# A change to a kernel

A Trainium2 kernel in raw Bass. Each change is traced through the code before it is run; then its result is given, and at the end why.

## The inputs

The reference program's inputs, by name, type and shape:

~~~text
x: float32 [4, 512, 128]
ctx_1024: float32 [4, 32, 128]
mask_BxSxS2_bf1: bool [4, 512, 32]
mask_BxS2_bf1: bool [4, 32]
mask_BxS2_ff1: float32 [4, 32]
L0_xattn_qkv_w: float32 [384, 128]
L0_xattn_qkv_b: float32 [384]
L0_xattn_sa_out_w: float32 [128, 128]
L0_xattn_sa_out_b: float32 [128]
L0_xattn_in_proj_w: float32 [384, 128]
L0_xattn_in_proj_b: float32 [384]
L0_xattn_mha_out_w: float32 [128, 128]
L0_xattn_mha_out_b: float32 [128]
L0_xattn_lin1_w: float32 [512, 128]
L0_xattn_lin1_b: float32 [512]
L0_xattn_lin2_w: float32 [128, 512]
L0_xattn_lin2_b: float32 [128]
L0_xattn_ln1_g: float32 [128]
L0_xattn_ln1_b: float32 [128]
L0_xattn_ln2_g: float32 [128]
L0_xattn_ln2_b: float32 [128]
L0_xattn_ln3_g: float32 [128]
L0_xattn_ln3_b: float32 [128]
L0_ffn_w_switch: float32 [128, 8]
L0_ffn_b_switch: float32 [8]
L0_ffn_w1: float32 [8, 128, 512]
L0_ffn_b1: float32 [8, 512]
L0_ffn_w2: float32 [8, 512, 128]
L0_ffn_b2: float32 [8, 128]
L1_xattn_Wq: float32 [128, 128]
L1_xattn_Wkv: float32 [128, 256]
L1_xattn_Wo: float32 [128, 128]
L1_ffn_slot_query: float32 [1, 16, 128]
L1_ffn_d_Wq: float32 [128, 128]
L1_ffn_d_Wk: float32 [128, 128]
L1_ffn_d_Wv: float32 [128, 128]
L1_ffn_d_Wo: float32 [128, 128]
L1_ffn_d_bq: float32 [128]
L1_ffn_d_bk: float32 [128]
L1_ffn_d_bv: float32 [128]
L1_ffn_d_bo: float32 [128]
L1_ffn_c_Wq: float32 [128, 128]
L1_ffn_c_Wk: float32 [128, 128]
L1_ffn_c_Wv: float32 [128, 128]
L1_ffn_c_Wo: float32 [128, 128]
L1_ffn_c_bq: float32 [128]
L1_ffn_c_bk: float32 [128]
L1_ffn_c_bv: float32 [128]
L1_ffn_c_bo: float32 [128]
L1_ffn_e_ln_g: float32 [16, 128]
L1_ffn_e_ln_b: float32 [16, 128]
L1_ffn_e_W1: float32 [16, 128, 512]
L1_ffn_e_b1: float32 [16, 512]
L1_ffn_e_Wg: float32 [16, 128, 512]
L1_ffn_e_bg: float32 [16, 512]
L1_ffn_e_W2: float32 [16, 512, 128]
L1_ffn_e_b2: float32 [16, 128]
L2_xattn_Wq: float32 [64, 128]
L2_xattn_Wk: float32 [64, 128]
L2_xattn_Wv: float32 [64, 128]
L2_xattn_Wout: float32 [128, 64]
L2_ffn_w_g: float32 [128, 8]
L2_ffn_c_fc: float32 [8, 128, 512]
L2_ffn_c_proj: float32 [8, 512, 128]
L3_xattn_wq: float32 [128, 128]
L3_xattn_bq: float32 [128]
L3_xattn_wk: float32 [128, 128]
L3_xattn_bk: float32 [128]
L3_xattn_wv: float32 [128, 128]
L3_xattn_bv: float32 [128]
L3_xattn_wo: float32 [128, 128]
L3_xattn_bo: float32 [128]
L3_ffn_router_w: float32 [8, 128]
L3_ffn_w1: float32 [8, 128, 256]
L3_ffn_b1: float32 [8, 256]
L3_ffn_w2: float32 [8, 256, 128]
L3_ffn_b2: float32 [8, 128]
~~~

## The kernel

This version passes the check below. Parts that the changes do not touch are left out, as marked.

~~~python
from contextlib import ExitStack
import numpy as np
import concourse.bass as bass
from concourse import mybir
ALU = mybir.AluOpType
ACT = mybir.ActivationFunctionType
AX = mybir.AxisListType
F32 = mybir.dt.float32
BF16 = mybir.dt.bfloat16
F32R = mybir.dt.float32r
U8 = mybir.dt.uint8
U32 = mybir.dt.uint32
P = 128
B = 4
S = 512
D = 128
NK = 32
C = S // P
E = 8
# ... lines 20 to 22 left out
CAP0 = int(0.5 * B * S / E)
CAP2 = int(2 * 1.25 * B * S / E)
# ... lines 25 to 55 left out
SEQ0 = [("fuse",), ("stats", None, "x", "only"), ("turn", "in", D, None, None), ("out", "L0so"),
# ... lines 57 to 60 left out
        ("stats", "out", "r"), ("scale", "x3"), ("gain",), ("stats", "x3", "x", "also"),
        ("turn", "x", D, None, None), ("router", "wr0"),
        ("count", "m0"), ("invert",)]
SEQ1 = [("stats", "m0", "x", "only"), ("turn", "x", D, None, None), *folded("L1"),
        ("stats", "out2", "x"), ("scale", "xn"), ("turn", "xn", D, None, "CB"), ("project", "Dk"), ("values",),
        ("dscore", 0), ("dscore", 1), ("dnorm",), ("dturn",), ("daverage",)]
SEQ2 = [*attention("CB"), ("out", "CBo"),
        ("stats", "out", "x", "only"), ("turn", "x", D, None, None), *folded("L2"),
        ("stats", "out2", "x", "also"), ("turn", "x", D, None, None), ("router", "wr2"), ("count", "m2"), ("place", "m2"), ("turn", "xs", D, None, None)]
CHOICE = SEQ2.index(("router", "wr2"))
SEQ3 = [("sum",), ("stats", "m2", "x"), ("scale", "xn"), ("turn", "xn", D, None, "L3"), ("project", "L3q"), *attention("L3"),
        ("out", "L3o"), ("stats", "out", "x"), ("scale", "xn"), ("turn", "xn", D, None, None), ("router", "wr3"), ("gap",), ("first",)]
AHEAD = 2 * B
LEAD = 6
BUSY_TURN = (4, 5, 5, 4)
NORM_X3 = 4
# ... lines 77 to 83 stand in the diff
LAST_TURN = sum(q[0] == "turn" for q in SEQ0 + SEQ1 + SEQ2 + SEQ3) - 1
TURNS_TO_SLOTS = sum(q[0] == "turn" for q in SEQ0 + SEQ1)
ALL_TURNS = [q[1] for q in SEQ0 + SEQ1 + SEQ2 + SEQ3 if q[0] == "turn"]
MIX_TURN = {q[3:]: i for i, q in enumerate(ALL_TURNS) if q.startswith("mix")}
def tiles_of(k):
    return BY_TOKEN[ALL_TURNS[k][3:]] if ALL_TURNS[k].startswith("mix") else tuple(range(B))
def told(k):
    return sum(q not in ("x", "xs", "in") for q in ALL_TURNS[:k])
def turns(k, t):
    return sum(len(tiles_of(i)) for i in range(k)) + sum(i <= t for i in tiles_of(k))
def wavefront(make, seq, late=None, rising=None):
    stages = [make[name](*how) if name in make else None for name, *how in seq]
    for step in range(len(stages) + B - 1):
        order = list(reversed(range(B)))
        if late and 0 <= step - B + 1 < len(seq) and seq[step - B + 1][0] == late:
            order = order[1:] + order[:1]
# ... lines 100 to 148 left out
def constants():
# ... lines 150 to 157 left out
    out[:, slice(*CON_AT["tokid"])] = 2 * S * (np.arange(B * C) // C) + 2 * C * p[:, None] + np.arange(B * C) % C
# ... lines 159 to 177 left out
def build(nc, ins, out):
    ctx = ExitStack()
    with ctx:
# ... lines 181 to 191 left out
        xnR = under("xnR", [P, B, S])
        xn = sb("xn", [P, B * C, D])
        xTR = under("xTR", [P, B, S])
        xT = sb("xT", [P, B, S])
        qTR = under("qTR", [P, B, S])
        qT = sb("qT", [P, B, S])
        bigR = under("bigR", [P, 4, B, S])
        rank_hot = under("rank_hot", [P, B * C, P], BF16)
        big = sb("big", [P, 4, B, S])
# ... lines 201 to 230 left out
        kr = under("kr", [P, NL0])
        kr_w = sb("kr_w", [P, NL0])
# ... lines 233 to 245 left out
        rz = sb("rz", [P, S])
        ring_flat = ring[:, :, :].rearrange("p a b -> p (a b)")
        w3 = moe_w[:, 0:E // 2, :].rearrange("p a (c n) -> p (a c) n", c=2)
        w1_high = {"m2": ring_r[:, :, :].rearrange("p a b -> p (a b)")[:, 0:E * 512].rearrange("p (e n) -> p e n", e=E),
                   "m3": moe_r[:, E // 2:E // 2 + E // 4, :].rearrange("p a (c n) -> p (a c) n", c=4)}
        w1_low = {"m2": moe_r[:, :, 0:512],
# ... lines 252 to 264 left out
        kf_t = xT[:, 0, 0:2 * B * NK]
# ... lines 266 to 284 left out
        have = sb("have", [P, 2 * B * C])
# ... lines 286 to 322 left out
        row_d = nc.dram_tensor("row0", (B * S, D), F32, kind="Internal").ap()
        tok_d = {"m2": nc.dram_tensor("tok2", (E * CAP2, D + 1), F32, kind="Internal").ap()}
        res_d = {"m0": nc.dram_tensor("res0", (B * S, D), F32, kind="Internal").ap(),
                 "m2": nc.dram_tensor("res2", (2 * B * S, D), F32, kind="Internal").ap()}
# ... lines 327 to 335 left out
        ld_m2 = sem("ld_m2")
# ... lines 337 to 344 left out
        gy_mm, gy_sb = sem("gy_mm"), sem("gy_sb")
# ... lines 346 to 374 left out
        x_high, x_low, low_ready = sem("x_high"), sem("x_low"), sem("low_ready")
        o_var, o_rstd = sem("o_var"), sem("o_rstd")
        slot_mm, slot_rows, slot_zero, e_h, e_silu, ey_use = (
            sem(n) for n in ("slot_mm", "slot_rows", "slot_zero", "e_h", "e_silu", "ey_use"))
        def W(name):
            return sq[:, slice(*SQ_AT[name])]
        def V(name, i=0, n=None):
            lo, hi = COL_AT[name]
            return col[:, lo + i:lo + i + (n or 1)]
        def ROW(name):
            return row[:, slice(*ROW_AT[name])]
        def K(name):
            return con[:, slice(*CON_AT[name])]
        ident = K("ident")
        choosers = sq[:, SQ_AT["wr0"][0]:SQ_AT["wr2"][1]]
        def bc(ap, shape, axes):
# ... lines 391 to 398 stand in the diff
                "L2": vr[0:64, :, :].rearrange("p b (c k) -> p b c k", c=C)}
        keys_in = V("ctxT", 0, B * NK)
        block = ctx.enter_context(nc.Block())
        def by_expert(ap):
            return ap.rearrange("p (k m) -> p k m", m=QT)[:, :, 0:P].rearrange("p k (j c) -> p k j c", c=32)[:, :, :, 0:B]
        def slot_cols(ap, order):
            return ap.rearrange(f"p (j k b) -> p {order}", j=4, b=B)
        def slot_unit(j):
            i, at = j // 3 % SLOT_BUFS, slice(512 * (j % 3), 512 * (j % 3) + 512)
            if i < RING:
                return ring[:, i, at]
            if i < 2 * RING:
                return moe_w[:, :, :].rearrange("p a b -> p (a b)")[:, 1536 * (i - RING):1536 * (i - RING + 1)][:, at]
            if i == 2 * RING:
                return kv[:, at]
            return kr_w[:, at] if j % 3 < 2 else rz[:, :]
        EY_ALL = 2 * SE // 3 + QK
        PLACED = {"m0": dict(cap=CAP0, eg=2, ranks=1, whole=0), "m2": dict(cap=CAP2, eg=1, ranks=2, whole=1)}
        for a in PLACED.values():
            a["nb"] = a["cap"] // P
            a["n"] = E - a["whole"]
            a["steps"] = a["cap"] // P
            a["groups"] = a["n"] // a["eg"]
# ... lines 422 to 427 stand in the diff
            return big[:, 2:4, t, :].rearrange("p g (c n) -> p g c n", c=C)[:, :, c, :]
        def moe_load(sp, name, w, F, done):
            for e in range(E):
                sp.dma_start(w[:, e, 0:F], ins[name + "w1"][e]).then_inc(done, 16)
                sp.dma_start(w[:, e, F:2 * F].rearrange("p (c n) -> p c n", n=D),
                             ins[name + "w2"][e].rearrange("(c p) n -> p c n", p=P)).then_inc(done, 16)
        whole_low = kr[:, :].rearrange("p (a n) -> p a n", a=2)
        whole_y = xn
# ... lines 436 to 442 stand in the diff
        @block.sync
        def _(sp):
            for t in range(B):
                sp.dma_start(x[:, C * t:C * t + C, :], ins["x"][t].rearrange("(c p) d -> p c d", p=P)).then_inc(ld_x[t], 16)
            sp.dma_start(row[:, 0:ROW_1], ins["row"][:, 0:ROW_1].to_broadcast([P, ROW_1])).then_inc(ld_r0, 16)
            sp.dma_start(sq[:, SQ_AT["L0q"][0]:SQ_AT["L0o"][1]], ins["sq"][:, SQ_AT["L0q"][0]:SQ_AT["L0o"][1]]).then_inc(ld_w, 16)
            sp.dma_start(row[:, ROW_1:], ins["row"][:, ROW_1:].to_broadcast([P, ROW_N - ROW_1])).then_inc(ld_r, 16)
            sp.dma_start(neg_in, ins["neg"]).then_inc(ld_r, 16)
            sp.dma_start(sq[:, SQ_AT["L0o"][1]:], ins["sq"][:, SQ_AT["L0o"][1]:]).then_inc(ld_w2, 16)
            sp.dma_start(wout2[:, :], ins["wout2"]).then_inc(ld_w2, 16)
            moe_load(sp, "m0", moe_w, 512, ld_m0)
            sp.wait_ge(zeroed, 1)
            for name, a in PLACED.items():
                nb = E * a["nb"]
                if name == "m2":
                    sp.dma_start(tok_d[name].rearrange("(p b) d -> p b d", b=nb), bc(zero[:, :], [P, nb, D + 1], [1])).then_inc(cleared, 16)
# ... lines 459 to 478 left out
            def rows_away():
                for t in range(B):
                    sp.wait_ge(tok_act, 4 * ROW_SCALE + t + 1)
                    sp.dma_start(row_d[t * S:(t + 1) * S, :].rearrange("(c p) d -> p c d", p=P), xn[:, C * t:C * t + C, :]).then_inc(rows_eb_out, 16)
            def placed_traffic(name, k):
                a = PLACED[name]
                g0 = PLACED["m0"]["groups"]
                if name == "m2":
                    sp.wait_ge(sent, SENT)
                for g in range(a["groups"] if name == "m2" else 0):
                    if g >= 2:
                        sp.wait_ge(gT_s, g0 + g - 1)
                    rows = slice((a["whole"] + g) * a["gb"] * P, (a["whole"] + g + 1) * a["gb"] * P)
# ... lines 492 to 495 left out
                for t in range(B):
                    if name == "m0":
                        sp.dma_start(yg0[:, C * t:C * t + C, :], res_d[name][t * S:(t + 1) * S, :].rearrange("(c p) d -> p c d", p=P)).then_inc(back[t], 16)
                    else:
                        sp.dma_start(yg[:, t, :, :, :].rearrange("p k c d -> p (k c) d"),
                                     res_d[name][2 * t * S:2 * (t + 1) * S, :].rearrange("(p a) d -> p a d", p=P)).then_inc(back[t], 16)
            for q in range(RING):
                slot_load(q)
            rows_away()
            placed_traffic("m0", 0)
            for q in range(RING, SLOT_BUFS):
                slot_load(q)
            sp.wait_ge(att_ready, B)
            sp.dma_start(eb1, ins["eb1"]).then_inc(rows_eb_out, 16)
            sp.dma_start(ebg, ins["ebg"]).then_inc(rows_eb_out, 16)
            for q in range(SLOT_BUFS, SE):
                sp.wait_ge(ey_use, q - SLOT_BUFS + 1)
                slot_load(q)
# ... lines 514 to 519 stand in the diff
                sp.dma_start(out[t].rearrange("(c p) d -> p c d", p=P), x[:, C * t:C * t + C, :]).then_inc(rows_eb_out, 16)
            sp.wait_ge(rows_eb_out, EB_IN + 16 * B)
        @block.tensor
        def _(pe):
            mm = nc.tensor.matmul
            n = dict(turn=0, proj=0, smax=0, att=0, blk=0, g=0, h=0, normed=0, after_average=0, mix=0, raw=0)
            source = {"xn": xn, "xs": xs, "x": x, "in": x}
            wq = {"L0q": W("L0q"), "Dk": W("Dk"), "CBq": W("CBq"), "L3q": W("L3q")}
            wout = {"L0so": W("L0v"), "L0o": W("L0o"), "CBo": W("CBo"), "L3o": W("L3o")}
            wr = {k: W(k) for k in ("wr0", "wr2", "wr3")}
            def turn(src, width, affine, fold):
                k = n["turn"]
                n["turn"] += 1
                mixes = src.startswith("mix")
                n["raw"] += src == "x"
                tok, raw_k = told(k), n["raw"]
                normed = None if n["after_average"] or mixes or src in ("x", "in") else n["normed"] - 1
                n["after_average"] = 0
                def stage(t):
# ... lines 539 to 544 left out
                    elif src == "x":
                        pe.wait_ge(sum_ready, 4 * raw_k + t - 3)
                    elif src != "xs":
# ... lines 548 to 559 left out
            def project(name):
# ... lines 561 to 564 left out
                def stage(t):
                    pe.wait_ge(xT_ready, turns(k, t))
                    mm(ps[2 * t + 1][0:width, :], w, xT[:, t, :], start=True, stop=True).then_inc(proj_mm, 1)
                return stage
            def out_tokens(name):
# ... lines 570 to 573 left out
                def stage(t):
# ... lines 575 to 582 left out
                    for c in range(C):
                        last = mm(ps[2 * t + 1][:, cols(c)], xT[0:width, t, cols(c)], w, start=True, stop=True)
                    last.then_inc(out_mm, 1)
                return stage
            def up(f):
                k, blk = n["turn"] - 1, n["blk"]
                n["blk"] += 1
                def stage(t):
# ... lines 591 to 595 left out
                    mm(ps[2 * t + 1 - f % 2][:, :], W("L0l1")[:, cols(f)], xT[:, t, :], start=True, stop=True).then_inc(blk_mm[t], 1)
# ... lines 597 to 687 left out
            def fscore(name):
                k, R = n["turn"] - 1, ATT[name]["R"]
                n["smax"] += 1
                def stage(t):
                    pe.wait_ge(xT_ready, turns(k, t))
                    pe.wait_ge(f_sb, 3)
                    for q in range(C):
                        c = chunk_at(name, q)
                        last = mm(ps[2 * t + 1][:, R * q:R * (q + 1)], xT[:, t, cols(c)], KF[name][:, t, :], start=True, stop=True)
# ... lines 697 to 712 left out
            def router(name):
                k = n["turn"] - 1
                n["normed"] += name in ("wr0", "wr2")
                def stage(t):
# ... lines 717 to 719 left out
                    for c in range(C):
                        last = mm(ps[2 * t + 1][:, c * E:(c + 1) * E], xT[:, t, cols(c)], wr[name], start=True, stop=True)
                    last.then_inc(lg_mm, 1)
                return stage
            def values():
                k = n["turn"] - 1
                def stage(t):
                    pe.wait_ge(xT_ready, turns(k, t))
                    for c in range(C):
                        last = mm(ps[2 * t][:, cols(c)], xT[:, t, cols(c)], W("Dv"), start=True, stop=True)
# ... lines 730 to 762 left out
            def count(name):
                k = 0 if name == "m0" else 1
                def stage(t):
                    pe.wait_ge(oh_ready, 4 * k + t + 1)
                    if name == "m0" and t == 0:
# ... lines 768 to 794 left out
            def keys():
                def stage(t):
                    if t == 0:
                        pe.wait_ge(ld_w, 16)
                        pe.wait_ge(fused, 2)
                        mm(ps[6][:, P:P + 2 * E], rz[:, 0:P], choosers, start=True, stop=True)
# ... lines 801 to 845 left out
                last.then_inc(f_mm, 1)
            def count_second():
                nb = B * C
                for c in range(nb):
                    mm(ps[1][:, 0:(nb + 1) * E], ones[:, :], bc(oh[:, c, :], [P, nb + 1, E], [1]), start=c == 0, stop=False)
                pe.wait_ge(oh_ready, 2 * B + 1)
                o = ps[1][:, E:(nb + 1) * E]
                mm(o, tri[:, :], oh[:, nb:2 * nb, :].rearrange("p a b -> p (a b)"), start=False, stop=False)
                for c in range(nb - 1):
                    last = mm(o[:, (c + 1) * E:], ones[:, :], bc(oh[:, nb + c, :], [P, nb - 1 - c, E], [1]),
                              start=False, stop=c == nb - 2)
                last.then_inc(cum_mm, 1)
            def keep_busy(bank, times):
                for _ in range(times):
                    mm(bank[:, :], ones[:, :], bc(tri[:, :], [P, C, P], [1]), start=True, stop=True)
            def product(o, high, low, x_high_, x_low_):
# ... lines 862 to 868 stand in the diff
                def hidden(t):
                    pe.wait_ge(low_ready, t + 1)
                    for f in range(4):
                        if t >= 1:
                            pe.wait_ge(h_act, n["h"] - 3)
                        product(ps[2 + f][:, :], w1_high["m2"][:, 0, cols(f)], w1_low["m2"][:, 0, cols(f)],
                                qTR[:, t, :], whole_low[:, t % 2, :])
                        n["h"] += 1
# ... lines 877 to 892 stand in the diff
                a = PLACED[name]
                nb, gb, eg, N = a["nb"], a["gb"], a["eg"], a["N"]
                if name == "m2":
                    pe.wait_ge(idx_ready, 2 * B)
                    pe.wait_ge(x_high, 1)
                    count_second()
                if name == "m0":
                    mm(ps[2][:, 0:SLOTS], W("Dq"), V("sqT", 0, SLOTS), start=True, stop=True).then_inc(dq_mm, 1)
                    fold_weights()
                if name == "m2":
                    whole_expert(loaded)
                    pe.wait_ge(idx_ready, 2 * B + 1)
                for att in prepares:
                    prepare(att, keys_in)
                if name == "m2":
                    pe.wait_ge(sent, SENT)
                    keep_busy(ps[7], BUSY // 2 + 2)
                g0, h0 = n["g"], n["h"]
                pe.wait_ge(loaded, 32 * E)
                if name == "m2":
                    pe.wait_ge(split, 8)
                def turn_group(g):
                    if name == "m2":
# ... lines 916 to 920 left out
                    for b in range(gb):
                        last = nc.tensor.transpose(ps[b // 4][:, cols(b % 4)], xg[:, g % 2, b * (D + 1):b * (D + 1) + D] if name == "m2" else xg0[:, g * gb + b, :], ident)
                    last.then_inc(gT_m, 1)
                    n["g"] += 1
                def hidden(i, between=None):
                    g, e = i // eg, i + a["whole"]
                    pe.wait_ge(gT_s, g0 + g + 1)
                    at = (i % eg) * a["cap"]
                    if name == "m0" and i == 0:
                        pe.wait_ge(qblk_ready, 1)
                    for f in range(4):
                        if name == "m0" and i == 0 and f == 3:
                            pe.wait_ge(f_sb, 2)
                        if name == "m2" and i == 0 and f == 2:
                            turn_group(1)
                        for j in range(a["pieces"]):
                            u = n["h"] - h0
                            if u >= 4:
                                pe.wait_ge(h_act, n["h"] - 3)
                            tokens = slice(at + j * N, at + (j + 1) * N)
                            if name == "m2":
                                high, low = w1_high[name][:, e, cols(f)], w1_low[name][:, e, cols(f)]
                                product(ps[2 + u % 4][:, 0:N], high, low, xg_high[:, g % 2, tokens], xg_low[:, g % 2, tokens])
                            else:
                                mm(ps[2 + u % 4][:, 0:N], moe_w[:, e, cols(f)], xgT[:, g % 2, tokens],
                                   start=True, stop=True).then_inc(h_mm, 1)
                            n["h"] += 1
                        if between:
                            between(f)
                    if i % eg == eg - 1 and g + 2 < a["groups"]:
                        turn_group(g + 2)
                    return n["h"]
                def results(i, units, blocks=range(nb)):
                    e = i + a["whole"]
                    pe.wait_ge(h_act, units)
                    for b in blocks:
                        q = i * nb + b
                        if q >= 2 or name == "m2":
                            pe.wait_ge(gy_sb, done0[name] + q - 1)
                        o = ps[6 + q % 2][:, cols(0)]
                        for f in range(4):
                            last = mm(o, hid[:, i % 2, f, cols(b)], moe_w[:, e, 512 + P * f:512 + P * f + P],
                                      start=f == 0, stop=f == 3 and bias is None)
                        if bias is not None:
                            last = mm(o, ident[0:E, e:e + 1].to_broadcast([E, P]), bias[:, :], start=False, stop=True)
                        last.then_inc(gy_mm, 1)
                turn_group(0)
                units = hidden(0)
                if name == "m0":
                    turn_group(1)
                early = a["n"] - 2 if name == "m2" else a["n"]
                for i in range(early):
                    nxt = hidden(i + 1) if i + 1 < a["n"] else None
                    results(i, units)
                    units = nxt
                if name == "m0":
                    fold_values()
                else:
                    between = lambda f: results(early, units, (range(0, 2), range(2, 4), range(4, nb), ())[f])
                    results(early + 1, hidden(early + 1, between))
# ... lines 981 to 995 left out
            def mixture(w, F, loaded, bias):
                FC = F // P
                units = list(mix_units)
                def hidden(i):
                    e, t = divmod(i, B)
                    for f in range(FC):
                        pe.wait_ge(h_act, n["h"] - 5)
                        mix_product(e, t, f, ps[(i * FC + f) % 6][:, :])
                    return n["h"]
                def outputs(i):
# ... lines 1006 to 1008 left out
                    elif i >= 2:
# ... lines 1010 to 1020 left out
                def bias_rows(tiles):
                    pe.wait_ge(gT_sb, 1)
                    for t in tiles:
# ... lines 1024 to 1028 left out
                pe.wait_ge(loaded, 32 * E)
                for i in range(B, LEAD):
                    units.append(hidden(i))
                pe.wait_ge(h_act, units[B - 1])
                for i in range(E * B):
                    if i == B:
                        bias_rows((0, 1))
                        units.append(hidden(i + LEAD))
# ... lines 1037 to 1040 left out
                    if i != B and i + LEAD < E * B:
                        units.append(hidden(i + LEAD))
            def slot_experts():
# ... lines 1044 to 1059 left out
                for i in range(2 * SE):
# ... lines 1061 to 1065 left out
                    elif i % 3 == 2:
# ... lines 1067 to 1073 left out
                for k in range(QK):
                    w = [unit(2 * SE + 4 * k + j) for j in range(4)]
                    for f in range(4):
                        for j in range(4):
                            last = mm(ps[5][quad(j), 0:D], uTm[:, f, quad(4 * k + j)], w[j][:, cols(f)],
                                      start=k == 0 and f == 0, stop=k == QK - 1 and f == 3)
                    last.then_inc(ey_use, 1)
                pe.wait_ge(slot_rows, 5)
                nc.tensor.transpose(ps[7][:, 0:P], orow[:, :], ident).then_inc(slot_mm, 1)
                pe.wait_ge(slot_rows, 6)
                prepare("CB", oT[:, :, :].rearrange("p b s -> p (b s)"))
            wavefront(make, SEQ0)
            placed("m0", 0, ld_m0, b2m0, [])
            pe.wait_ge(gy_st[1], stores("m0", PLACED["m0"]["n"] // 2))
            keep_busy(ps[2], BUSY - 4)
            wavefront(make, SEQ1)
# ... lines 1090 to 1095 stand in the diff
        @block.scalar
        def _(act):
            A = nc.scalar.activation
            n = dict(turn=0, proj=0, blk=0, h=0, moe=0, norm=0, scale=0, smax=0)
            def turn(src, width, affine, fold):
                k = n["turn"]
                n["turn"] += 1
                def stage(t):
                    if t not in tiles_of(k):
                        return
                    act.wait_ge(turned, turns(k, t))
                    if affine:
                        A(xT[:, t, :], ps[2 * t][:, :], ACT.Identity, bias=V("b" + affine), scale=V("g" + affine)).then_inc(xT_ready, 1)
                    elif src == "soft":
                        A(big[:, 0, t, 256:256 + P * width], ps[2 * t][:, 0:P * width], ACT.Identity).then_inc(xT_ready, 1)
                    elif src == "xs":
                        A(xT[:, t, :], ps[2 * t + 1][:, :], ACT.Identity).then_inc(xT_ready, 1)
                        A(qTR[:, t, :], ps[2 * t + 1][:, :], ACT.Identity).then_inc(x_high, 1)
                    else:
                        A(xT[:, t, :], ps[2 * t][:, :], ACT.Identity).then_inc(xT_ready, 1)
# ... lines 1116 to 1189 left out
                    if also and t == B - 1:
                        round_keys("L0")
                return stage
            def router(name):
                return scale({"wr0": "rows", "wr2": "xs"}[name]) if name != "wr3" else None
            def round_keys(name):
                a = ATT[name]
                if name == "CB":
                    for t in range(B):
                        act.wait_ge(kb_ready, B * KV[name] + t + 1)
                        A(KR[name][0:a["PD"], t, :], KB[name][0:a["PD"], t, :], ACT.Identity).then_inc(kr_ready, 1)
                    return
                act.wait_ge(kb_ready, B * KV[name] + B)
                A(KR[name][0:a["PD"], :, :], KB[name][0:a["PD"], :, :], ACT.Identity).then_inc(kr_ready, B)
            make = dict(stats=stats, scale=scale, turn=turn, project=project, prob=prob, up=up, dscore=dscore, dturn=dturn, score=counted, fscore=counted, fsoft=fsoft, router=router)
            def chances():
# ... lines 1206 to 1214 stand in the diff
                        A(hid[:, t % 2, f, 0:S], ps[2 + f][:, :], fn).then_inc(h_act, 1)
                        n["h"] += 1
            def placed(name, k, fn, bias):
                a = PLACED[name]
                for i in range(a["n"]):
                    e = i + a["whole"]
                    if name == "m2" and i == 2:
                        round_keys("L3")
                    if i >= 2 or name == "m2":
                        act.wait_ge(gy_mm, done0[name] + (a["steps"] * (i - 1) if i else -1))
                    for f in range(4):
                        for j in range(a["pieces"]):
                            u = n["h"] - units0[name]
                            act.wait_ge(h_mm, n["h"] + 1)
                            A(hid[:, i % 2, f, j * a["N"]:(j + 1) * a["N"]], ps[2 + u % 4][:, 0:a["N"]], fn,
                              bias=V(bias, e * 4 + f) if bias else 0.0).then_inc(h_act, 1)
                            n["h"] += 1
            def mix_unit(e, t, f):
                act.wait_ge(h_mm, n["h"] + 1)
                bank = ps[2 * t + f] if e == 0 else ps[(2 * (e * B + t) + f) % 6]
                A(big[:, 2 * (e % 2) + f, t, :], bank[:, :], ACT.Gelu, bias=V("m3b1", 2 * e + f)).then_inc(h_act, 1)
# ... lines 1236 to 1255 left out
            A(early[:, :], half[:, 0:1], ACT.Identity)
            act.wait_ge(ld_vo, 16)
            A(xT[:, 0, 0:D], W("L0v"), ACT.Identity, scale=-1.0 / D, accum_out=gs[:, 0:1]).then_inc(vo_centred, 1)
            act.wait_ge(vo_centred, 1)
            A(W("L0v"), W("L0v"), ACT.Identity, bias=gs[:, 0:1]).then_inc(vo_centred, 1)
            act.wait_ge(ld_c, 32)
            wavefront(make, SEQ0)
            placed("m0", 0, ACT.Relu, "m0b1")
            wavefront(make, SEQ1)
            queries = project("CBq")
            for t in range(B):
                queries(t)
            act.wait_ge(e_h, 1)
            A(eu, uu, ACT.Silu).then_inc(e_silu, 1)
            act.wait_ge(e_h, 2)
            A(eg, gg, ACT.Silu).then_inc(e_silu, 1)
# ... lines 1272 to 1279 stand in the diff
        @block.vector
        def _(dve):
            v = nc.vector
            n = dict(chain=0, out=0, smax=0, att=0, lg=0, norm=0, fold=0, two=0, mix=0, soft=0, raw=0)
            nb = B * C
            def link(i):
                n["chain"] += 1
                i.then_inc(dve_chain, 1)
                dve.wait_ge(dve_chain, n["chain"])
            def chunks(t):
                return slice(C * t, C * t + C)
            def stats(added, dst, raw=None, also=None):
                n["norm"] += 1
                n["raw"] += bool(raw and added)
                fold, out_k, raw_k = n["fold"], n["out"], n["raw"]
                if added in ("out", "out2", "m2"):
                    n["out"] += 1
                d = r if dst == "r" else x
                def stage(t):
# ... lines 1299 to 1320 left out
                    elif added == "out2":
# ... lines 1322 to 1326 left out
                    elif added == "x3":
# ... lines 1328 to 1331 left out
                    elif added == "m2":
                        dve.wait_ge(out_mm, 4 * out_k + t + 1)
                        link(v.tensor_tensor(x[:, tt, :], x[:, tt, :], ps[2 * t][:, :].rearrange("p (c d) -> p c d", c=C), ALU.add))
                    elif added:
# ... lines 1336 to 1405 left out
            def mix(name):
# ... lines 1407 to 1424 left out
                def stage(t):
# ... lines 1426 to 1431 left out
                    link(v.reciprocal(rz[:, :], ps[2 * t + 1][:, :]))
                    dve.wait_ge(av_mm, 4 * att + t + 1)
                    v.tensor_tensor(xT[:, t, :], ps[2 * t][:, :], rz[:, :], ALU.mult).then_inc(tok_ready, 1)
                return stage
            def router(name):
                k, norm = n["lg"], n["norm"]
                n["lg"] += 1
                def stage(t):
# ... lines 1440 to 1446 left out
                    elif name == "wr3":
# ... lines 1448 to 1499 left out
            def count(name):
                k = 0 if name == "m0" else 1
                def stage(t):
                    dve.wait_ge(cum_mm, 4 * k + t + 1)
                    counted = ps[2 * t][:, 0:C * E].rearrange("p (c e) -> p c e", e=E)
                    if name == "m2":
# ... lines 1506 to 1522 left out
            def prepared(name):
# ... lines 1524 to 1531 left out
                o, i_ = kts[0:a["PD"], 0:B * a["nk"]], ps[kb_][0:a["PD"], 0:B * a["nk"]]
                b = {"L0": "L0bk", "L3": "L3bk", "CB": "CBbk"}.get(name)
                if b:
                    v.tensor_scalar(o, i_, V(b), None, ALU.add).then_inc(k_sb, 1)
                else:
                    v.tensor_copy(o, i_).then_inc(k_sb, 1)
                dve.wait_ge(v_mm, k + 1)
                RB, PD = a["RB"], a["PD"]
                o = vr[0:RB, :, 0:PD]
                i_ = ps[vb_][0:RB, 0:B * PD].rearrange("p (b d) -> p b d", b=B)
                b = {"L0": "L0mvb", "L3": "L3vb", "CB": "CBvb"}.get(name)
                if b:
                    v.tensor_tensor(o, i_, bc(ROW(b)[0:RB, :], [RB, B, PD], [1]), ALU.add).then_inc(v_sb, 1)
                else:
                    v.tensor_copy(o, i_).then_inc(v_sb, 1)
            def out(name):
                if name != "L0so":
                    return None
                def stage(t):
                    if t == 0:
                        dve.wait_ge(fuse_mm, 1)
                        v.tensor_scalar(rz[:, 0:P], ident, -1.0 / D, None, ALU.add)
# ... lines 1554 to 1605 left out
            def set_masks():
                dve.wait_ge(ld_s, 16 * (6 + 4))
                for i_ in range(2):
                    v.tensor_scalar(madd_t[:, :, 2 * i_:2 * i_ + 2, :],
                                    mask_tok[:, :, :].rearrange("p (t j i) k -> p t i j k", j=2, i=2)[:, :, i_, :, :], -1.0, BIG, ALU.add, ALU.mult)
                v.tensor_scalar(madd2[:, :, :], mask2[:, :, :], -1.0, BIG, ALU.add, ALU.mult)
                v.tensor_scalar(m3c[:, :], mask3c[:, :], -1.0, 1e4, ALU.add, ALU.mult)
                v.tensor_copy(row0_r[:, :], ident[:, 0:1])
                v.tensor_scalar(m3r[:, :, :], mask3[:, :, :], -1.0, 1e4 / ATT["L3"]["scale"], ALU.add, ALU.mult).then_inc(set_up, 1)
            def second_largest(normed=True):
                v.scalar_tensor_tensor(out=lg2[:, :, :], in0=oh[:, 0:nb, :], scalar=-BIG, in1=lg[:, :, :],
                                       op0=ALU.mult, op1=ALU.add)
                i = v.tensor_tensor(ga[:, :, :], lg[:, :, :], bc(gm[:, :], [P, nb, E], [2]), ALU.subtract)
                n["two"] += 1
                if normed:
                    i.then_inc(gate_e, 1)
                else:
                    link(i)
            def whole_low_of(t):
                dve.wait_ge(x_high, t + 1)
                if t >= 2:
# ... lines 1627 to 1633 stand in the diff
                nb_, gb_, eg = a["nb"], a["gb"], a["eg"]
                g0 = 0 if name == "m0" else PLACED["m0"]["groups"]
                def group(g):
                    dve.wait_ge(gT_m, g0 + g + 1)
                    if g >= 2:
                        dve.wait_ge(h_mm, units0[name] + 4 * a["pieces"] * eg * (g - 1))
                    for j in range(0, gb_, 4):
                        m = min(4, gb_ - j)
                        piece = slice(j * P, (j + m) * P)
                        if name == "m2":
                            link(v.tensor_copy(xg_high[:, g % 2, piece], ps[j // 4][:, 0:m * P]))
                            v.tensor_tensor(xg_low[:, g % 2, piece], ps[j // 4][:, 0:m * P], xg_high[:, g % 2, piece].bitcast(F32),
                                            ALU.subtract)
                        else:
                            i = v.tensor_copy(xgT[:, g % 2, piece], ps[j // 4][:, 0:m * P])
                    if name == "m2":
                        number = xg[:, g % 2, 0:gb_ * (D + 1)].rearrange("p (b d) -> p b d", d=D + 1)[:, :, D]
                        at = 40 + (a["whole"] + g) * gb_
                        link(v.tensor_scalar(dest_f[:, g % 2, :], K("pos"), first_n[:, g + 1:g + 2], float(C), ALU.is_ge, ALU.mult))
                        i = v.tensor_tensor(dest[:, at:at + gb_], dest_f[:, g % 2, :], number, ALU.add)
                    i.then_inc(gT_s, 1)
                group(0)
                group(1)
                for i_ in range(a["n"]):
                    g = i_ // eg
# ... lines 1659 to 1665 stand in the diff
                            i = v.tensor_scalar(diagonal(j), ident, wgt[:, j:j + 1], None, ALU.mult)
                        link(i)
                    if name == "m0":
                        for c in range(2 * i_, 2 * i_ + 2):
                            i = v.scalar_tensor_tensor(out=x[:, c, :], in0=xn[:, c, :], scalar=drop[:, c:c + 1], in1=x[:, c, :],
                                                       op0=ALU.mult, op1=ALU.add)
                        link(i)
                    if i_ >= 2 or k:
                        dve.wait_ge(gy_st[i_ % 2], stores(name, i_ // 2))
                    for b in range(nb_):
                        q = i_ * nb_ + b
                        dve.wait_ge(gy_mm, done0[name] + q + 1)
                        v.tensor_copy(ysb[:, i_ % 2, cols(b)], ps[6 + q % 2][:, cols(0)]).then_inc(gy_sb, 1)
            def fetched(name, t):
                dve.wait_ge(back[t], 16)
                tt = chunks(t)
# ... lines 1682 to 1709 left out
            evacuate("m0", 0)
# ... lines 1711 to 1751 left out
            link(v.tensor_tensor(lg2[:, :, :], oh[:, 0:nb, :], oh[:, nb:2 * nb, :], ALU.add))
            whole_low_of(0)
            whole_low_of(1)
            dve.wait_ge(gate_ep, 1)
            dve.wait_ge(cum_mm, 2 * B + 1)
            v.tensor_copy(first_n[:, :], ps[1][:, 0:E])
            places(ps[1][:, E:(nb + 1) * E].rearrange("p (c e) -> p c e", e=E), slice(nb, 2 * nb), CAP2, "base2")
            link(v.tensor_tensor(lg2[:, :, :], lg2[:, :, :], ga[:, :, :], ALU.mult))
            link(v.tensor_reduce(gs[:, :], lg2[:, :, :], AX.X, ALU.add))
            link(v.reciprocal(gs[:, :], gs[:, :]))
            link(v.tensor_tensor(lg2[:, :, :], lg2[:, :, :], bc(gs[:, :], [P, nb, E], [2]), ALU.mult))
            for k in range(2):
                kk = slice(nb * k, nb * (k + 1))
                link(v.tensor_tensor(gb[:, kk, :], gb[:, kk, :], lg2[:, :, :], ALU.mult))
            link(v.tensor_reduce(wgt[:, :], gb[:, :, :], AX.X, ALU.add))
            link(v.tensor_tensor(have[:, 0:nb], gb[:, 0:nb, 0], gb[:, nb:2 * nb, 0], ALU.add))
# ... lines 1768 to 1777 stand in the diff
            first_largest(lg[:, :, :], oh[:, 0:nb, :], slice(0, nb))
            dve.wait_ge(oh_ready, 2 * B + 2)
            second_largest()
            dve.wait_ge(gate_e, n["two"])
            first_largest(lg2[:, :, :], oh[:, nb:2 * nb, :], slice(0, nb))
            dve.wait_ge(oh_ready, 2 * B + 3)
            link(v.tensor_tensor(lg2[:, :, :], oh[:, 0:nb, :], oh[:, nb:2 * nb, :], ALU.add))
            dve.wait_ge(gate_ep, 2)
            link(v.tensor_reduce(gs[:, :], ga[:, :, :], AX.X, ALU.add))
            link(v.reciprocal(gs[:, :], gs[:, :]))
            link(v.tensor_tensor(ga[:, :, :], ga[:, :, :], bc(gs[:, :], [P, nb, E], [2]), ALU.mult))
            link(v.tensor_tensor(lg2[:, :, :], lg2[:, :, :], ga[:, :, :], ALU.mult))
            link(v.tensor_reduce(gs[:, :], lg2[:, :, :], AX.X, ALU.add))
            link(v.tensor_scalar(gs[:, :], gs[:, :], 1e-9, None, ALU.add))
            link(v.reciprocal(gs[:, :], gs[:, :]))
            v.tensor_tensor(gate[:, :, :], lg2[:, :, :], bc(gs[:, :], [P, nb, E], [2]), ALU.mult).then_inc(gate_ready, 1)
# ... lines 1794 to 1799 left out
        def _(pool):
# ... lines 1801 to 1804 left out
            def link(i):
                n["chain"] += 1
                i.then_inc(pool_chain, 1)
                pool.wait_ge(pool_chain, n["chain"])
# ... lines 1809 to 1866 left out
            def maxima(name):
                if name not in ("CB", "L3"):
                    return None
                mix, w, width, loaded = ("m2", moe_w, 512, ld_m2) if name == "CB" else ("m3", w3, 256, ld_m3)
                def stage(t):
                    if t == 0:
                        pool.wait_ge(loaded, 32 * E)
# ... lines 1874 to 1881 left out
            def fscore(name):
                if name != "L2":
                    return None
                return lambda t: split_expert("m2", moe_w, 512, E // 2 + t)
            def router(name):
# ... lines 1887 to 1889 left out
                def stage(t):
                    pool.wait_ge(x_high, B + t + 1)
                    g_.tensor_tensor(xnR[:, t, :], xT[:, t, :], qTR[:, t, :].bitcast(F32), ALU.subtract).then_inc(x_low, 1)
                return stage
            def count(name):
# ... lines 1895 to 1900 left out
                return stage if name == "m0" else place(name)
            def gather():
                pool.wait_ge(rows_ready, 1)
                pool.wait_ge(rows_eb_out, 16 * B)
                for e in range(E):
                    g_.indirect_dma_start(out=xg0[:, e, :], out_offset=None, in_=row_d,
                                          in_offset=bass.IndirectOffsetOnAxis(ap=rows_at[:, e:e + 1], axis=0), bounds_check=B * S - 1,
# ... lines 1908 to 1910 left out
            def send(name, j):
                g_.indirect_dma_start(out=tok_d[name], out_offset=bass.IndirectOffsetOnAxis(ap=to_slot[:, j:j + 1], axis=0),
                                      in_=xs[:, j % (B * C), :], in_offset=None, bounds_check=E * PLACED[name]["cap"] - 1,
                                      oob_is_err=False).then_inc(sent, 16)
            def place(name):
                k = 0 if name == "m0" else 1
                xs_scaled = n["scale"] - 1
                if name == "m0":
# ... lines 1919 to 1973 left out
            def deliver(name, seen):
                a = PLACED[name]
                for i in range(a["n"]):
                    for b in range(a["nb"]):
                        pool.wait_ge(gy_sb, done0[name] + i * a["nb"] + b + 1)
                        at = (40 if seen else 0) + (i + a["whole"]) * a["nb"] + b
                        g_.indirect_dma_start(out=res_d[name], out_offset=bass.IndirectOffsetOnAxis(ap=dest[:, at:at + 1], axis=0),
                                              in_=ysb[:, i % 2, cols(b)], in_offset=None, bounds_check=a["ranks"] * B * S - 1,
# ... lines 1982 to 1991 left out
            deliver("m0", 0)
# ... lines 1993 to 2006 left out
            for j in range(B * C, 2 * B * C):
                send("m2", j)
            pool.wait_ge(sent, SENT)
            by_heads("L3")
            deliver("m2", 1)
            wavefront(make, SEQ3)
def kernel(**inputs):
# ... lines 2014 to 2073 left out
    out = nc.dram_tensor("out_x", (B, S, D), F32, kind="ExternalOutput").ap()
    build(nc, ins, out)
    got = _run(nc, [arrays], core_ids=[0])
    return got.results[0]["out_x"]
~~~

## The check

Each version is built for the chip and then run in the instruction-level simulator with its race detector on. The run must end, and the outputs must be finite and agree with the reference within bounds. A version can fail by a data race, a semaphore race, a deadlock, NaN or inf, wrong values, a read of memory that it has not written, or a refusal by the build. The simulator fills memory that was never written with NaN and refuses most reads of bytes that still belong to an earlier tile.

## Change 1, to the kernel above

~~~diff
--- before.py
+++ after.py
@@ -77,7 +77,7 @@
 X3_SCALE = [q[:2] for q in SEQ0 if q[0] == "scale"].index(("scale", "x3"))
 ACT_SHARE = 2
 BUSY = 14
-BUSY_RETURN = 40
+BUSY_RETURN = 8
 EB_IN = 16 * (B + 2)
 SENT = 16 * (2 * B * C + 2)
 ROW_SCALE = sum(q[0] == "scale" for q in SEQ0)
@@ -391,8 +391,8 @@
             for i in axes:
                 ap = ap.unsqueeze(i)
             return ap.to_broadcast(shape)
-        units0 = {"m0": 0, "whole": 4 * E, "m2": 4 * E + C * B}
-        done0 = {"m0": 0, "whole": E, "m2": E + B}
+        units0 = {"m0": 0, "whole": 4 * E, "m2": 4 * E + C * (B - 1)}
+        done0 = {"m0": 0, "whole": E, "m2": E + B - 1}
         cols = lambda c: slice(P * c, P * c + P)
         KV = {"L0": 0, "CB": 1, "L3": 2}
         vf_t = {"L1": rep[:, :, :].rearrange("p b (c h k) -> p b c h k", c=2, h=2),
@@ -422,6 +422,7 @@
             a["gb"] = a["nb"] * a["eg"]
             a["pieces"] = 1 if a["cap"] <= 512 else 2
             a["N"] = a["cap"] // a["pieces"]
+        done0["last"] = done0["m2"] + PLACED["m2"]["n"] * PLACED["m2"]["nb"]
         def soft(name, t):
             return big[:, 0, t, 0:C * ATT[name]["R"]].rearrange("p (c h k) -> p c h k", c=C, h=ATT[name]["H"])
         def probs_T(t, c):
@@ -436,7 +437,7 @@
         def diagonal(j):
             if j < 24:
                 return ring_flat[:, E * 512 + B * D + P * j:E * 512 + B * D + P * (j + 1)]
-            return kr_w[:, S + P * (j - 24):S + P * (j - 23)] if j < 28 else rz[:, P * (j - 28):P * (j - 27)]
+            return xT[:, B - 1, P * (j - 24):P * (j - 23)] if j < 28 else rz[:, P * (j - 28):P * (j - 27)]
         def stores(name, experts):
             before = 0 if name == "m0" else 16 * PLACED["m0"]["nb"] * E // 2
             return before + 16 * PLACED[name]["nb"] * experts
@@ -514,6 +515,7 @@
             sp.wait_ge(ey_use, EY_ALL)
             moe_load(sp, "m2", moe_w, 512, ld_m2)
             placed_traffic("m2", 1)
+            sp.wait_ge(gy_mm, done0["last"] + 1)
             moe_load(sp, "m3", w3, 256, ld_m3)
             for t in range(B):
                 sp.wait_ge(y_used, E * B + t + 1)
@@ -862,7 +864,7 @@
                 mm(o, high, x_high_, start=True, stop=False)
                 mm(o, high, x_low_, start=False, stop=False)
                 mm(o, low, x_high_, start=False, stop=True).then_inc(h_mm, 1)
-            def whole_expert(loaded):
+            def whole_expert(loaded, late=False):
                 pe.wait_ge(loaded, 32 * E)
                 pe.wait_ge(split, 8)
                 pe.wait_ge(x_high, B)
@@ -877,16 +879,21 @@
                     return n["h"]
                 def results(t, units):
                     pe.wait_ge(h_act, units)
-                    if t >= 2:
+                    if t == B - 1:
+                        pe.wait_ge(gy_sb, done0["last"] - 1)
+                    elif t >= 2:
                         pe.wait_ge(gy_sb, done0["whole"] + t - 1)
                     for c in range(C):
                         for f in range(4):
                             last = mm(ps[6 + t % 2][:, cols(c)], hid[:, t % 2, f, cols(c)], moe_w[:, 0, 512 + P * f:512 + P * f + P],
                                       start=f == 0, stop=f == 3)
                     last.then_inc(gy_mm, 1)
+                if late:
+                    results(B - 1, hidden(B - 1))
+                    return
                 units = hidden(0)
-                for t in range(B):
-                    nxt = hidden(t + 1) if t + 1 < B else None
+                for t in range(B - 1):
+                    nxt = hidden(t + 1) if t + 2 < B else None
                     results(t, units)
                     units = nxt
             def placed(name, k, loaded, bias, prepares):
@@ -1090,6 +1097,7 @@
             slot_experts()
             wavefront(make, SEQ2, None, CHOICE)
             placed("m2", 1, ld_m2, None, ["L3"])
+            whole_expert(ld_m2, True)
             keep_busy(ps[2], BUSY_RETURN)
             wavefront(make, SEQ3)
             mixture(w3, 256, ld_m3, b2_blocks)
@@ -1206,9 +1214,11 @@
                 act.wait_ge(gate_e, n["moe"] + 1)
                 A(ga[:, :, :], ga[:, :, :], ACT.Exp).then_inc(gate_ep, 1)
                 n["moe"] += 1
-            def whole_expert(fn):
-                for t in range(B):
-                    if t >= 2:
+            def whole_expert(fn, tiles):
+                for t in tiles:
+                    if t == B - 1:
+                        act.wait_ge(gy_mm, done0["last"] - PLACED["m2"]["nb"])
+                    elif t >= 2:
                         act.wait_ge(gy_mm, done0["whole"] + t - 1)
                     for f in range(4):
                         act.wait_ge(h_mm, n["h"] + 1)
@@ -1272,8 +1282,9 @@
             round_keys("CB")
             wavefront(make, SEQ2, None, CHOICE)
             chances()
-            whole_expert(ACT.Gelu)
+            whole_expert(ACT.Gelu, range(B - 1))
             placed("m2", 1, ACT.Gelu, None)
+            whole_expert(ACT.Gelu, (B - 1,))
             wavefront(make, SEQ3)
             chances()
             mixture()
@@ -1627,7 +1638,7 @@
                     dve.wait_ge(h_mm, units0["whole"] + C * (t - 1))
                 v.tensor_tensor(whole_low[:, t % 2, :], xT[:, t, :], qTR[:, t, :].bitcast(F32), ALU.subtract).then_inc(low_ready, 1)
             def whole_out(t):
-                dve.wait_ge(gy_mm, done0["whole"] + t + 1)
+                dve.wait_ge(gy_mm, done0["last"] + 1 if t == B - 1 else done0["whole"] + t + 1)
                 v.tensor_copy(whole_y[:, chunks(t), :], ps[6 + t % 2][:, :].rearrange("p (c d) -> p c d", c=C)).then_inc(gy_sb, 1)
             def evacuate(name, k):
                 a = PLACED[name]
@@ -1659,7 +1670,7 @@
                     if i_ % eg == eg - 1 and g + 2 < a["groups"]:
                         group(g + 2)
                     if name == "m2":
-                        for c in range(nb * i_ // a["n"], nb * (i_ + 1) // a["n"]):
+                        for c in range((nb - C) * i_ // a["n"], (nb - C) * (i_ + 1) // a["n"]):
                             i = v.scalar_tensor_tensor(out=x[:, c, :], in0=whole_y[:, c, :], scalar=have[:, c:c + 1], in1=x[:, c, :],
                                                        op0=ALU.mult, op1=ALU.add)
                         for j in range(2 * nb * i_ // a["n"], 2 * nb * (i_ + 1) // a["n"]):
@@ -1768,10 +1779,16 @@
             whole_low_of(2)
             whole_out(0)
             whole_low_of(3)
-            for t in range(1, B):
+            for t in range(1, B - 1):
                 whole_out(t)
             prepared("L3")
             evacuate("m2", 1)
+            whole_out(B - 1)
+            dve.wait_ge(gy_sb, done0["last"] + 1)
+            for c in range(nb - C, nb):
+                i = v.scalar_tensor_tensor(out=x[:, c, :], in0=whole_y[:, c, :], scalar=have[:, c:c + 1], in1=x[:, c, :],
+                                           op0=ALU.mult, op1=ALU.add)
+            link(i)
             v.tensor_tensor(b2_blocks, bc(b2m3[:, :], [P, C, D], [1]), bc(K("chunk"), [P, C, D], [2]), ALU.mult)
             wavefront(make, SEQ3, "mix")
             dve.wait_ge(lg_read, B)
~~~

### Trace

1. The hunks, in order.
- BUSY_RETURN goes from 40 to 8: filler matmuls into ps[2].
- units0["m2"] and done0["m2"] shrink by one tile.
- done0["last"] is new.
- diagonal(24..27) moves from kr_w[:, S:] to xT[:, 3, :].
- SP waits for gy_mm at done0["last"] + 1 before the m3 load into w3.
- PE whole_expert does tiles 0..2 early. Tile 3 comes after placed("m2"), through ps[2..5], ps[7] and hid[:, 1].
- ACT splits the same way, with a new wait for tile 3.
- DVE whole_out(3) moves after evacuate. The in-loop x additions cover chunks 0..11, and chunks 12..15 are added afterwards.

2. Constants. CAP2 = 640, so m2 has nb = 5, n = 7, pieces = 2, N = 320 and steps = 5. m0 has nb = 1 and n = 8. h_mm and h_act: m0 makes 32, the early whole tiles 12 (to 44 = units0["m2"]), m2 makes 7·4·2 = 56 (to 100), and the late tile 4 (to 104). The old total was 32+16+56 = 104, so the mixture starts at the same count. gy_mm and gy_sb: 8, then 3 (to 11 = done0["m2"]), then 35 (to 46 = done0["last"]), then 47. The old total was also 47. PLACED holds n and nb before the new done0 line, so it evaluates.

3. Early PE loop, `for t in range(B - 1)`. t = 0 calls hidden(1), t = 1 calls hidden(2) since 3 < 4, and t = 2 gives None. results(2) waits for gy_sb at 8+1 = 9, which is whole_out(0), the previous user of ps[6]. It also waits for h_act at 44. Thus ps[2..5] are free for m2's first four units, which carry no wait.

4. Parity. Three tiles now precede m2, so the last one sits in ps[6], not ps[7]. m2 block q = 0 also takes ps[6], and waits `gy_sb, done0[name] + q - 1` = 10. That covers whole_out(1) only, while tile 2's evacuation is count 11. Can the matmul hit ps[6] while DVE reads it? Before results(0), PE passes hidden(0), which waits for gT_s at g0+1. DVE increments that in group(0), inside evacuate, after whole_out(2) and prepared("L3") on its queue. The Trainium skill's PSUM page calls VectorE's queue strict FIFO, and group(0) also passes its own link waits. The gT_s value therefore follows whole_out(2). Block q = 1 waits for 11 itself. The short wait is covered by another line.

5. The same parity in hid. Tile 2 used hid[:, 0], and ACT placed i = 0 writes hid[:, 0] after gy_mm ≥ 11-1 = 10, one short of tile 2's results. ACT then waits for h_mm at 45, made by the first m2 hidden unit. PE issues that after results(2), and the TensorE page of the Trainium skill says matmuls start and complete in program order. So tile 2's results have finished reading hid[:, 0]. i = 1 waits for 11, i = 2 for 16, i = 6 for 36.

6. Late tile on PE. hidden(3) starts at n = 100 and waits for h_act at 97, then 98, 99 and 100. Unit 96 was u = 52 in ps[2], so each bank has been read. results(3) waits for h_act at 104 and gy_sb at 45. Block q = 33 was in ps[7] and counts 11+34 = 45, while q = 34 is in ps[6]. ps[7] is free, and gy_mm becomes 47.

7. Late tile on ACT. It waits for gy_mm at 46-5 = 41 = 11+6·5, which is all of i = 5, the last user of hid[:, 1]. Then h_mm is 101 to 104. It does not wait for gy_mm 47, so there is no cycle. DVE drains all 35 blocks before whole_out(3), and PE needs only 45 from it.

8. Late tile on DVE. whole_out(3) waits for gy_mm at 47, copies ps[7] into whole_y chunks 12..15 and makes gy_sb 47. DVE waits for 47 before the additions, so the read after write is fenced. In the loop, 12·i/7 gives chunk 0 at i = 0, chunks 5 at i = 3, and chunks 10, 11 at i = 6; together 0..11. The tail adds 12..15 and links. `i` is always bound.

9. Inputs kept for the late tile. whole_low slot 1 is kr columns 512..1023. whole_low_of(3) writes it after h_mm at 40, when tile 1 is done, and nothing printed rewrites it. The old diagonals 24..27 would have, at i = 5 (j = 22..26) and i = 6 (27..31), and these are the ones that moved. round_keys("L3") at i = 2 writes KR["L3"]. Could that be this half of kr? In the passing code diagonals 24..27 were written over this half after the rounding and lived until the sum, so KR["L3"], needed by later attention, has to be disjoint. qTR[:, 3, :] is written by the "xs" turn, and no printed line writes it before SEQ3. Where KB["L3"], xg_high, hid and yg live is left out.

10. Diagonals in xT[:, 3, 0:512]. Last prior readers: PE's wr2 router, whose logits DVE has already consumed, and DVE's own whole_low_of(3), which group(0)'s link waits cover. Indices 24..27 are rank 1 of chunks 8..11, so the sum of tile 2 reads them. The next writer of xT[:, 3] is ACT's turn of tile 3 in SEQ3. That follows DVE stats on tile 3, which wait for out_mm from the tile 3 sum; PE issued the tile 2 sum before it. Dtype stays F32, as with kr_w.

11. Weights. The late tile reads moe_w[:, 0, 512:], moe_r[:, 0, 0:512] and ring_r[:, 0:512]. Diagonals in the ring start at column 4608, so they miss it. The w3 load covers moe_w[:, 0:4], and SP waits for gy_mm 47 first. Pool's m3 split waits for ld_m3, so it follows too. The repeated waits on loaded, split and x_high hold already met values.

12. SP loads yg inside placed_traffic before the gy_mm 47 wait, so those loads may overlap the late tile. Does yg share bytes with hid[:, 1] or qTR[:, 3]? Those lines are left out, so no fault can be shown. In SEQ3, ps[2] is free after h_act 104. ps[7] is next written for tile 3 behind its DVE stats, after whole_out(3).

13. keep_busy(ps[7]) inside placed("m2") now overwrites tile 1's bank rather than tile 3's. Its guard in prepare is not printed, but whole_out(1) is earlier on DVE than the old whole_out(3), so an order that protected the latter through DVE progress still holds.

14. Weighing. The counts agree everywhere, and both parity slips are covered. The riskiest printed access is m2 block 0 writing ps[6] after tile 2, closed by `pe.wait_ge(gT_s, g0 + g + 1)`. What remains is unseen aliasing of hid, qTR, kr and yg over a longer lifetime. The forecast is a pass.

Verdict before the run: it passes the check (chance of passing: 73 in 100).

### Result

The version passed the check.

## Why change 1 passed

A near version read memory that it had not written, or went out of bounds:

~~~text
RuntimeError: Attempt to read data for sbuf tensor kr (id: 38) accessed memory that's potentially conflicting with
  - kr_w (line 182, 
~~~

From that version to this one:

~~~diff
--- before.py
+++ after.py
@@ -438,5 +438,5 @@
             if j < 24:
                 return ring_flat[:, E * 512 + B * D + P * j:E * 512 + B * D + P * (j + 1)]
-            return kr_w[:, S + P * (j - 24):S + P * (j - 23)] if j < 28 else rz[:, P * (j - 28):P * (j - 27)]
+            return xT[:, B - 1, P * (j - 24):P * (j - 23)] if j < 28 else rz[:, P * (j - 28):P * (j - 27)]
         def stores(name, experts):
             before = 0 if name == "m0" else 16 * PLACED["m0"]["nb"] * E // 2
~~~

The change lengthens the life of the operands that the late tile reads. Tile 3's `hidden` now runs after `placed("m2", 1, ld_m2, None, ["L3"])` and reads `whole_low[:, t % 2, :]`. With t = 3 that is slot 1, `kr` columns 512 to 1023, filled by `whole_low_of(3)` before evacuation begins.

DVE's evacuation writes `diagonal(24)` to `diagonal(26)` at i_ = 5 and `diagonal(27)` at i_ = 6. The near version put them in `kr_w[:, S + P * (j - 24):S + P * (j - 23)]`, again columns 512 to 1023. The late product would then read diagonal data as its low part. The message names a read of `kr` in conflict with `kr_w`. It is cut off before any instruction, but the kernel before the change passed with these diagonals in `kr_w`, and the only read of this half that the change moves behind them is the late matmul's.

The kept line is `return xT[:, B - 1, P * (j - 24):P * (j - 23)] if j < 28`, the only difference between the versions. In the kernel before the change, the same `kr_w` place was safe because all four `whole_expert` tiles came before the m2 groups on PE, and DVE ran `whole_out(3)` before `evacuate("m2", 1)`.

The deciding rule, that the simulator refuses most reads under the old name of bytes rewritten under another name, comes from the message and the check. On a chip the near version would likely compute wrong values; not run.

The trace in hindsight. The forecast was right. Step 9 decided it: it placed `whole_low` slot 1 at `kr` columns 512..1023 and put diagonals 22..26 at i = 5 and 27..31 at i = 6, so the old place would have overwritten a live operand. Step 4 closed the short `gy_sb` wait through `gT_s`.



Step 9's claim about `KR["L3"]` is inferred from the earlier passing kernel. Steps 10, 12 and 13 rest partly on left-out lines: the sum, the placement of `yg` and `hid`, and the guard in `prepare`. For the simulator's check, the pass settles those doubts and the overlap of `KR["L3"]`; it settles nothing about the chip.

To carry over. When one iteration of a computation is moved behind later work, list each operand it still reads and check every write of that later work, under every name that overlays the same bytes, scratch such as the diagonals included.
